# Graph attention layer, then thirty normalised feed-forward rounds per node, with residual

A Trainium2 kernel in Tile, and a series of changes to it. Each change is traced through the code, then its result is given.

The prologue normalises the 6250 node rows, projects them through TensorE into the DRAM table `tab`, and checks from `dst` whether the windowed path applies; `flag` then chooses `fast()` or `slow()`. In `fast()`, each group of 28 edge tiles gathers rows by indirect DMA, forms a softmax with running maxima from two scans, and accumulates weighted rows in the PSUM tile `agg` before storing them to `par`. Units of up to four node tiles run in lanes as generators: each adds the residual and then does thirty rounds of `ffn_front` (ScalarE and VectorE) and `ffn_back` (transposes and matmuls). `attend` yields 14 times a group, and lane steps are traced between its parts. Order comes from the tracked reads and writes of each tile and from the slots of each tag, which are handed on only after a tile's last access.

## The inputs

The reference program's inputs, by name, type and shape:

~~~text
x: float32 [6250, 256]
src: int32 [206250]
dst: int32 [206250]
L0_gnn_W: float32 [256, 256]
L0_gnn_att_src: float32 [4, 64]
L0_gnn_att_dst: float32 [4, 64]
L0_gnn_bias: float32 [256]
L0_ffn_ln_w: float32 [256]
L0_ffn_ln_b: float32 [256]
L0_ffn_W: float32 [256, 256]
L0_ffn_b: float32 [256]
~~~

## The kernel

This version passes the check below.

~~~python
from contextlib import ExitStack
import concourse.bass as bass
import concourse.tile as tile
from concourse import mybir
from concourse.bass import ds
F32 = mybir.dt.float32
BF16 = mybir.dt.bfloat16
I32 = mybir.dt.int32
AF = mybir.ActivationFunctionType
ALU = mybir.AluOpType
AX = mybir.AxisListType
PSUM = bass.MemoryType.PSUM
DRAM = bass.MemoryType.DRAM
P = 128
C = 256
NH = 4
HD = 64
HW = HD + 2
ROW = NH * HW
EPS = 1e-5
SLOPE = 0.2
N_ITERS = 30
SUBT = 7
GS = 4
GT = SUBT * GS
WIN = 32
BIG = 1e30
PAD_DST = 20000.0
LANES = 4
HEAD = [2, 2]
TAIL = [2, 2, 1]
STEPS = [1]
RS_C = 1.835255410905403e-20
def win_layout(ratio):
    return [max(0, min(WIN - 14, round((P * k + P / 2) / ratio + 0.5 - 7))) for k in range(SUBT)]
def gnn_ffn(tc, x, src, dst, gw, att_s, att_d, gbias, lnw, lnb, fw, fb, out):
    nc = tc.nc
    ctx = ExitStack()
    N = x.shape[0]
    E = src.shape[0]
    NT = -(-E // P)
    NSUB = -(-NT // SUBT)
    NG = -(-NSUB // GS)
    NB = -(-NG * GT // P)
    NTN = -(-N // P)
    n0s = [min(P * t, N - P) for t in range(NTN)]
    ratio = E / N
    CK = win_layout(ratio)
    WW = 14
    NPAD = N + WIN
    tiles_of = [list(range(SUBT * s, min(SUBT * s + SUBT, NT))) for s in range(NSUB)]
    cp = ctx.enter_context(tc.tile_pool(name="const", bufs=1))
    dp = ctx.enter_context(tc.tile_pool(name="dram", bufs=1, space=DRAM))
    tab = dp.tile([N, ROW], F32, name="tab")
    nd3 = dp.tile([NPAD, 24], BF16, name="nd3")
    par = [dp.tile([NPAD, ROW], F32, name=f"par{i}") for i in range(2)]
    smd = dp.tile([NB * P + 2, P], F32, name="smd")
    dld = dp.tile([NSUB, SUBT * P], BF16, name="dld")
    x1d = dp.tile([NTN, P, C], F32, name="x1d")
    ident = cp.tile([P, P], F32, name="ident")
    nc.gpsimd.memset(ident, 0.0)
    nc.gpsimd.affine_select(out=ident, in_=ident, pattern=[[-1, P]], compare_op=ALU.not_equal, fill=1.0, base=0, channel_multiplier=1)
    ones = cp.tile([P, P], F32, name="ones")
    nc.gpsimd.memset(ones, 1.0)
    inv = cp.tile([P, P], F32, name="inv")
    nc.gpsimd.memset(inv, 1.0 / C)
    ninv = cp.tile([P, P], F32, name="ninv")
    nc.gpsimd.memset(ninv, -1.0 / C)
    iow_i = cp.tile([P, WW], I32, name="iow_i")
    nc.gpsimd.iota(iow_i, pattern=[[1, WW]], base=0, channel_multiplier=0)
    iow = cp.tile([P, WW], BF16, name="iow")
    nc.vector.tensor_copy(iow, iow_i)
    iop_i = cp.tile([P, 1], I32, name="iop_i")
    nc.gpsimd.iota(iop_i, pattern=[[0, 1]], base=0, channel_multiplier=1)
    iop2 = cp.tile([P, 1], I32, name="iop2")
    nc.vector.tensor_scalar(iop2, iop_i, WIN - 1, None, ALU.bitwise_and)
    iop = cp.tile([P, 1], F32, name="iop")
    nc.vector.tensor_copy(iop, iop2)
    gb = cp.tile([P, C], F32, name="gb")
    nc.sync.dma_start(gb, gbias.rearrange("(o c) -> o c", o=1).to_broadcast([P, C]))
    srcT = cp.tile([P, NB * P], I32, name="srcT")
    loc = cp.tile([P, NSUB * SUBT], BF16, name="loc")
    d0i = cp.tile([1, NSUB], I32, name="d0i")
    wext = cp.tile([P, 2, ROW + NH], F32, name="wext")
    wq = cp.tile([P, 2, C], F32, name="wq")
    nd8 = cp.tile([P, NTN, 8], F32, name="nd8")
    flag_i = cp.tile([1, 1], I32, name="flag_i")
    def rsqrt(pool, ve, k, tag):
        w = pool.tile([P, k], F32, name=f"{tag}w", tag=f"{tag}w")
        a = pool.tile([P, k], F32, name=f"{tag}a", tag=f"{tag}a")
        nc.vector.tensor_scalar(w.bitcast(I32), ve.bitcast(I32), 1, 0x7FFFFFFF, ALU.logical_shift_right, ALU.bitwise_xor)
        nc.vector.tensor_scalar(w, w, RS_C, None, ALU.mult)
        for _ in range(3):
            nc.vector.tensor_tensor(a, w, w, ALU.mult)
            nc.vector.scalar_tensor_tensor(a, a, -0.5, ve, ALU.mult, ALU.mult)
            nc.vector.scalar_tensor_tensor(w, a, 1.5, w, ALU.add, ALU.mult)
        return w
    with tc.tile_pool(name="pro1", bufs=1) as p1, tc.tile_pool(name="pro2", bufs=2) as p2, \
            tc.tile_pool(name="props", bufs=2, space=PSUM) as pp:
        w0 = p1.tile([P, 2, C], F32, name="w0")
        nc.sync.dma_start(w0, gw.rearrange("(k p) c -> p k c", p=P))
        asb = p1.tile([P, C], F32, name="asb")
        nc.sync.dma_start(asb, att_s.rearrange("h f -> (h f)").rearrange("(o c) -> o c", o=1).to_broadcast([P, C]))
        adb = p1.tile([P, C], F32, name="adb")
        nc.sync.dma_start(adb, att_d.rearrange("h f -> (h f)").rearrange("(o c) -> o c", o=1).to_broadcast([P, C]))
        for k in range(2):
            v = wext[:, k, 0:ROW].rearrange("p (h w) -> p h w", w=HW)
            nc.vector.tensor_copy(v[:, :, 0:HD], w0[:, k, :].rearrange("p (h f) -> p h f", f=HD))
            nc.vector.memset(v[:, :, HD:HD + 1], 0.0)
            for b, o in ((asb, v[:, :, HD + 1:HW]), (adb, wext[:, k, ROW:ROW + NH].unsqueeze(2))):
                m = p2.tile([P, C], F32, name="wm")
                nc.vector.tensor_tensor(m, w0[:, k, :], b, ALU.mult)
                nc.vector.tensor_reduce(o, m.rearrange("p (h f) -> p h f", f=HD), AX.X, ALU.add)
        XB = 8
        for t0 in range(0, NTN, XB):
            ts_ = list(range(t0, min(t0 + XB, NTN)))
            xb = p2.tile([P, XB, C], F32, name="xb")
            full = [t for t in ts_ if P * (t + 1) <= N]
            if full:
                nc.sync.dma_start(xb[:, :len(full), :], x[P * full[0]:P * (full[-1] + 1), :].rearrange("(t p) c -> p t c", p=P))
            if len(full) < len(ts_):
                nc.sync.dma_start(xb[:, len(full), :], x[N - P:N, :])
            st = p2.tile([P, XB, 6], F32, name="st")
            mv = p2.tile([P, XB, 2], F32, name="mv")
            for j in range(len(ts_)):
                nc.vector.bn_stats(st[:, j, :], xb[:, j, :])
                nc.vector.bn_aggr(mv[:, j, :], st[:, j, :])
            k = len(ts_)
            ve = p2.tile([P, XB], F32, name="ve")
            nc.vector.tensor_scalar(ve[:, :k], mv[:, :k, 1], EPS, None, ALU.add)
            r = rsqrt(p2, ve[:, :k], k, "pr")
            for j, t in enumerate(ts_):
                g = p2.tile([P, C], F32, name="g")
                nc.vector.tensor_scalar(g, xb[:, j, :], mv[:, j, 0:1], r[:, j:j + 1], ALU.subtract, ALU.mult)
                gt_ps = pp.tile([P, 2, P], F32, name="gt_ps")
                for c in range(2):
                    nc.tensor.transpose(gt_ps[:, c, :], g[:, c * P:(c + 1) * P], ident)
                gt = p2.tile([P, 2, P], F32, name="gt")
                nc.scalar.copy(gt, gt_ps)
                h_ps = pp.tile([P, ROW + NH], F32, name="h_ps")
                for c in range(2):
                    nc.tensor.matmul(h_ps, gt[:, c, :], wext[:, c, :], start=(c == 0), stop=(c == 1))
                ht = p2.tile([P, ROW], F32, name="ht")
                nc.scalar.copy(ht, h_ps[:, 0:ROW])
                hv = ht.rearrange("p (h w) -> p h w", w=HW)
                nc.gpsimd.memset(hv[:, :, HD:HD + 1], 1.0)
                nc.vector.tensor_copy(nd8[:, t, 0:NH], h_ps[:, ROW:ROW + NH])
                nc.vector.tensor_copy(nd8[:, t, NH:8], hv[:, :, HD + 1])
                nc.sync.dma_start(tab[n0s[t]:n0s[t] + P, :], ht)
        nb3 = p1.tile([P, NTN, 3, 8], BF16, name="nb3")
        rem = p1.tile([P, NTN, 8], F32, name="rem")
        nc.vector.tensor_copy(nb3[:, :, 0, :], nd8)
        nc.vector.tensor_tensor(rem, nd8, nb3[:, :, 0, :], ALU.subtract)
        nc.vector.tensor_copy(nb3[:, :, 1, :], rem)
        nc.vector.tensor_tensor(rem, rem, nb3[:, :, 1, :], ALU.subtract)
        nc.vector.tensor_copy(nb3[:, :, 2, :], rem)
        nf = N // P
        nc.sync.dma_start(nd3[0:nf * P, :].rearrange("(t p) v -> p t v", p=P), nb3[:, :nf, :, :].rearrange("p t a v -> p t (a v)"))
        if nf < NTN:
            o = nf * P - (N - P)
            nc.sync.dma_start(nd3[nf * P:N, :], nb3[o:P, nf, :, :].rearrange("p a v -> p (a v)"))
        zb = p1.tile([P, 24], BF16, name="zb")
        nc.vector.memset(zb, 0.0)
        nc.sync.dma_start(nd3[N:NPAD, :], zb[0:WIN, :])
        zt = p1.tile([P, 4 * ROW], F32, name="zt")
        nc.gpsimd.memset(zt, 0.0)
        for d in par:
            q = NPAD // (4 * P)
            for i in range(q):
                nc.sync.dma_start(d[4 * P * i:4 * P * (i + 1), :].rearrange("(p k) r -> p (k r)", p=P), zt)
            for a in range(4 * P * q, NPAD, P):
                b = min(a + P, NPAD)
                nc.sync.dma_start(d[a:b, :], zt[0:b - a, 0:ROW])
        fwn = p1.tile([P, 2, C], F32, name="fwn")
        nc.sync.dma_start(fwn, fw.rearrange("(k p) c -> p k c", p=P))
        lnc = p1.tile([P, 2, 2], F32, name="lnc")
        nc.sync.dma_start(lnc[:, 0, :], lnw.rearrange("(k p) -> p k", p=P))
        nc.sync.dma_start(lnc[:, 1, :], lnb.rearrange("(k p) -> p k", p=P))
        fbr = p1.tile([1, C], F32, name="fbr")
        nc.sync.dma_start(fbr, fb.rearrange("(o c) -> o c", o=1))
        wt = p1.tile([P, 2, C], F32, name="wt")
        for kc in range(2):
            wt_ps = pp.tile([P, C], F32, name="wt_ps")
            for kd in range(2):
                nc.tensor.transpose(wt_ps[:, kd * P:(kd + 1) * P], fwn[:, kd, kc * P:(kc + 1) * P], ident)
            nc.vector.tensor_copy(wt[:, kc, :], wt_ps)
            nc.vector.tensor_scalar(wq[:, kc, :], wt[:, kc, :], lnc[:, 0, kc:kc + 1], None, ALU.mult)
        kb_ps = pp.tile([P, C], F32, name="wt_ps")
        for kc in range(2):
            lbb = p2.tile([P, P], F32, name="lbb")
            nc.vector.tensor_scalar(lbb, inv, lnc[:, 1, kc:kc + 1], None, ALU.mult)
            nc.tensor.matmul(kb_ps, lbb, wt[:, kc, :], start=(kc == 0), stop=False)
            nc.tensor.matmul(kb_ps, ninv, wq[:, kc, :], start=False, stop=False)
        nc.tensor.matmul(kb_ps, inv[0:1, :], fbr, start=False, stop=True)
        for kc in range(2):
            nc.vector.tensor_tensor(wq[:, kc, :], wq[:, kc, :], kb_ps, ALU.add)
        def load_rows(a, pad, nm):
            r_i = p1.tile([P, NB, P], I32, name=f"{nm}_i")
            nfb = E // (P * P)
            nc.gpsimd.memset(r_i[:, nfb:NB, :], int(pad))
            if nfb:
                nc.sync.dma_start(r_i[:, :nfb, :], a[0:nfb * P * P].rearrange("(b p j) -> p b j", p=P, j=P))
            rest = E - nfb * P * P
            fr = rest // P
            if fr:
                nc.sync.dma_start(r_i[0:fr, nfb, :], a[nfb * P * P:nfb * P * P + fr * P].rearrange("(p j) -> p j", j=P))
            if rest % P:
                nc.sync.dma_start(r_i[fr:fr + 1, nfb, 0:rest % P], a[nfb * P * P + fr * P:E].rearrange("(o j) -> o j", o=1))
            r_f = p1.tile([P, NB, P], F32, name=f"{nm}_f")
            nc.vector.tensor_copy(r_f, r_i)
            return r_f
        sf = load_rows(src, 0, "src")
        df = load_rows(dst, PAD_DST, "dst")
        dstT = p1.tile([P, NB * P], F32, name="dstT")
        for b in range(NB):
            for f, o in ((sf, srcT), (df, dstT)):
                tp = pp.tile([P, P], F32, name="gt_ps")
                nc.tensor.transpose(tp, f[:, b, :], ident)
                nc.vector.tensor_copy(o[:, b * P:(b + 1) * P], tp)
        d0f = p1.tile([1, NSUB], F32, name="d0f")
        nc.vector.tensor_copy(d0f, dstT[0:1, 0:NSUB * SUBT].rearrange("o (s k) -> o s k", k=SUBT)[:, :, 0])
        nc.vector.tensor_copy(d0i, d0f)
        d0_ps = pp.tile([P, NSUB], F32, name="h_ps")
        nc.tensor.matmul(d0_ps, ones[0:1, :], d0f, start=True, stop=True)
        d0b = p1.tile([P, NSUB], F32, name="d0b")
        nc.scalar.copy(d0b, d0_ps)
        lv = loc.rearrange("p (s k) -> p s k", k=SUBT)
        dv = dstT[:, 0:NSUB * SUBT].rearrange("p (s k) -> p s k", k=SUBT)
        for k in range(SUBT):
            nc.vector.scalar_tensor_tensor(lv[:, :, k], dv[:, :, k], float(-CK[k]), d0b, ALU.add, ALU.subtract)
        rowb = p1.tile([1, NB * P + 1], F32, name="rowb")
        nc.vector.memset(rowb[:, 0:1], -1.0)
        nc.sync.dma_start(rowb[:, 1:NB * P + 1], dstT[P - 1:P, :])
        l1 = p1.tile([P, NB, 1], F32, name="l1")
        l1_ps = pp.tile([P, NB], F32, name="h_ps")
        for b in range(NB):
            nc.tensor.matmul(l1_ps[:, b:b + 1], rowb[0:1, b * P:(b + 1) * P], ones[0:1, 0:1], start=True, stop=True)
        nc.vector.tensor_copy(l1[:, :, 0], l1_ps)
        sm = p1.tile([P, NB, P], F32, name="sm")
        nc.vector.tensor_tensor(sm[:, :, 1:P], df[:, :, 1:P], df[:, :, 0:P - 1], ALU.is_equal)
        nc.vector.tensor_tensor(sm[:, :, 0:1], df[:, :, 0:1], l1, ALU.is_equal)
        nc.vector.tensor_scalar(sm, sm, 2 * BIG, -BIG, ALU.mult, ALU.add)
        nc.sync.dma_start(smd[1:NB * P + 1, :].rearrange("(b p) j -> p b j", p=P), sm)
        edge = p1.tile([1, P], F32, name="edge")
        nc.vector.memset(edge, -BIG)
        nc.sync.dma_start(smd[0:1, :], edge)
        nc.sync.dma_start(smd[NB * P + 1:NB * P + 2, :], edge)
        for s0 in range(0, NSUB, P):
            s1 = min(s0 + P, NSUB)
            dl_i = p2.tile([P, SUBT * P], I32, name="dl_i")
            fl = min(s1, E // (SUBT * P))
            if fl < s1:
                nc.gpsimd.memset(dl_i, int(PAD_DST))
            if fl > s0:
                nc.sync.dma_start(dl_i[0:fl - s0, :], dst[s0 * SUBT * P:fl * SUBT * P].rearrange("(p j) -> p j", j=SUBT * P))
            if fl < s1:
                nc.sync.dma_start(dl_i[fl - s0:fl - s0 + 1, 0:E - fl * SUBT * P], dst[fl * SUBT * P:E].rearrange("(o j) -> o j", o=1))
            dl_f = p2.tile([P, SUBT * P], F32, name="dl_f")
            nc.vector.tensor_copy(dl_f[:s1 - s0], dl_i[:s1 - s0])
            dl_b = p2.tile([P, SUBT * P], BF16, name="dl_b")
            nc.vector.tensor_scalar(dl_b[:s1 - s0], dl_f[:s1 - s0], dl_f[:s1 - s0, 0:1], None, ALU.subtract)
            nc.sync.dma_start(dld[s0:s1, :], dl_b[:s1 - s0])
        slack = p1.tile([P, 8], F32, name="slack")
        nc.vector.memset(slack, 1.0)
        dif = p1.tile([P, NB, P - 1], F32, name="dif")
        nc.vector.tensor_tensor(dif, df[:, :, 1:P], df[:, :, 0:P - 1], ALU.subtract)
        nc.vector.tensor_reduce(slack[:, 0:1], dif, AX.XY, ALU.min)
        row = p1.tile([1, NB * P], F32, name="row")
        nc.vector.tensor_tensor(row, dstT[0:1, :], rowb[:, 0:NB * P], ALU.subtract)
        nc.vector.tensor_reduce(slack[0:1, 1:2], row, AX.X, ALU.min)
        nc.vector.tensor_tensor(row[:, 1:NT], dstT[0:1, 1:NT], rowb[:, 0:NT - 1], ALU.subtract)
        nc.vector.tensor_reduce(slack[0:1, 2:3], row[:, 1:NT], AX.X, ALU.min)
        nc.vector.tensor_scalar(slack[0:1, 2:3], slack[0:1, 2:3], -1.0, None, ALU.add)
        mm = p1.tile([P, 4], F32, name="mm")
        nc.vector.memset(mm, 0.0)
        lastp = E - (NT - 1) * P
        nc.vector.tensor_reduce(mm[:, 0:1], loc[:, 0:NT - 1], AX.X, ALU.min)
        nc.vector.tensor_reduce(mm[:, 1:2], loc[:, 0:NT - 1], AX.X, ALU.max)
        nc.vector.tensor_copy(mm[0:lastp, 2:3], loc[0:lastp, NT - 1:NT])
        nc.vector.tensor_copy(slack[:, 3:4], mm[:, 0:1])
        nc.vector.tensor_scalar(slack[:, 4:5], mm[:, 1:2], -1.0, float(WW - 1), ALU.mult, ALU.add)
        nc.vector.tensor_scalar(mm[:, 3:4], mm[:, 2:3], -1.0, float(WW - 1), ALU.mult, ALU.add)
        nc.vector.tensor_tensor(slack[:, 5:6], mm[:, 2:3], mm[:, 3:4], ALU.min)
        nc.vector.tensor_tensor(row[:, 0:NSUB - 2], d0f[:, 2:NSUB], d0f[:, 0:NSUB - 2], ALU.subtract)
        nc.vector.tensor_reduce(slack[0:1, 6:7], row[:, 0:NSUB - 2], AX.X, ALU.min)
        nc.vector.tensor_scalar(slack[0:1, 6:7], slack[0:1, 6:7], float(-WIN), None, ALU.add)
        lin_i = p1.tile([1, NSUB], I32, name="lin_i")
        nc.gpsimd.iota(lin_i, pattern=[[1, NSUB]], base=-2, channel_multiplier=0)
        nc.vector.tensor_copy(row[:, 0:NSUB], lin_i)
        nc.vector.scalar_tensor_tensor(row[:, 0:NSUB], row[:, 0:NSUB], -SUBT * P / ratio, d0f, ALU.mult, ALU.add)
        nc.vector.tensor_reduce(slack[0:1, 7:8], row[:, 0:NSUB], AX.X, ALU.min)
        smin = p1.tile([P, 1], F32, name="smin")
        nc.vector.tensor_reduce(smin, slack, AX.X, ALU.min)
        nc.vector.tensor_scalar(smin, smin, 0.0, None, ALU.is_lt)
        fl_ps = pp.tile([1, 1], F32, name="h_ps")
        nc.tensor.matmul(fl_ps, ones[:, 0:1], smin, start=True, stop=True)
        nc.vector.tensor_copy(flag_i, fl_ps)
    behind = [min(NSUB, int(P * (t + 1) * ratio / (SUBT * P)) + 3) for t in range(NTN)]
    def natural(pool, rows, z0, x1):
        pe = pool.tile([P, ROW], F32, name="pe")
        po = pool.tile([P, ROW], F32, name="po")
        hn = pool.tile([P, ROW], F32, name="hn")
        xt = pool.tile([P, C], F32, name="xt")
        nc.sync.dma_start(pe, par[0][rows, :])
        nc.sync.dma_start(po, par[1][rows, :])
        nc.sync.dma_start(hn, tab[rows, :])
        nc.sync.dma_start(xt, x[rows, :])
        nc.vector.tensor_tensor(pe, pe, po, ALU.add)
        pv = pe.rearrange("p (h w) -> p h w", w=HW)
        hv = hn.rearrange("p (h w) -> p h w", w=HW)
        q = pool.tile([P, 4, NH], F32, name="q")
        den, num = pv[:, :, HD], pv[:, :, HD + 1]
        nc.vector.tensor_scalar(q[:, 0, :], den, 1e-30, None, ALU.max)
        nc.vector.reciprocal(q[:, 0, :], q[:, 0, :])
        nc.vector.tensor_scalar(q[:, 1, :], den, 1e-30, None, ALU.is_lt)
        nc.vector.tensor_tensor(q[:, 0, :], q[:, 0, :], num, ALU.mult)
        nc.vector.tensor_tensor(q[:, 0, :], q[:, 0, :], q[:, 1, :], ALU.max)
        nc.vector.tensor_tensor(q[:, 2, :], den, q[:, 0, :], ALU.add)
        nc.vector.reciprocal(q[:, 2, :], q[:, 2, :])
        av = po[:, 0:C].rearrange("p (h f) -> p h f", f=HD)
        nc.vector.tensor_tensor(av, hv[:, :, 0:HD], q[:, 0, :].unsqueeze(2).to_broadcast([P, NH, HD]), ALU.mult)
        nc.vector.tensor_tensor(av, av, pv[:, :, 0:HD], ALU.add)
        nc.vector.tensor_tensor(av, av, q[:, 2, :].unsqueeze(2).to_broadcast([P, NH, HD]), ALU.mult)
        nc.vector.tensor_tensor(po[:, 0:C], po[:, 0:C], gb, ALU.add)
        nc.vector.scalar_tensor_tensor(x1, po[:, 0:C], 0.0, xt, ALU.max, ALU.add)
        st = pool.tile([P, 6], F32, name="nst")
        mv = pool.tile([P, 2], F32, name="nmv")
        nc.vector.bn_stats(st, x1)
        nc.vector.bn_aggr(mv, st)
        ve = pool.tile([P, 1], F32, name="nve")
        nc.vector.tensor_scalar(ve, mv[:, 1:2], EPS, None, ALU.add)
        r = rsqrt(pool, ve, 1, "nr")
        nc.vector.tensor_scalar(z0, x1, mv[:, 0:1], r, ALU.subtract, ALU.mult)
    def ffn_front(lane, w, z):
        pool, ln = lane
        s = pool.tile([P, w, C], F32, name="s", tag=f"s{ln}")
        st = pool.tile([P, w, 6], F32, name="fst", tag=f"st{ln}")
        mv = pool.tile([P, w, 2], F32, name="fmv", tag=f"mv{ln}")
        for a in range(0, w, 2):
            b, zh = min(a + 2, w), z[a // 2]
            nc.scalar.activation(s[:, a:b, :], zh, AF.Tanh)
            nc.vector.scalar_tensor_tensor(s[:, a:b, :], s[:, a:b, :], 0.01, zh, ALU.mult, ALU.add)
            nc.scalar.activation(s[:, a:b, :], s[:, a:b, :], AF.Silu)
            for j in range(a, b):
                nc.vector.bn_stats(st[:, j, :], s[:, j, :])
                nc.vector.bn_aggr(mv[:, j, :], st[:, j, :])
        ve = pool.tile([P, w], F32, name="fve", tag=f"ve{ln}")
        nc.vector.tensor_scalar(ve, mv[:, :, 1], EPS, None, ALU.add)
        r = rsqrt(pool, ve, w, f"fr{ln}")
        cc = pool.tile([P, w], F32, name="fcc", tag=f"cc{ln}")
        nc.vector.tensor_tensor(cc, mv[:, :, 0], r, ALU.mult)
        nc.vector.tensor_scalar(cc, cc, -1.0, 1.0, ALU.mult, ALU.add)
        return s, r, cc
    def ffn_back(lane, psum, w, s, r, cc):
        pool, ln = lane
        outs = []
        for a in range(0, w, 2):
            n = min(2, w - a)
            tp = psum.tile([P, 2, 2, P], F32, name="tp")
            for j in range(a, a + n):
                nc.scalar.activation(s[:, j, :], s[:, j, :], AF.Identity, scale=r[:, j:j + 1], bias=cc[:, j:j + 1])
                for c in range(2):
                    nc.tensor.transpose(tp[:, c, j - a, :], s[:, j, c * P:(c + 1) * P], ident)
            gt = pool.tile([P, 2, 2, P], F32, name="fgt", tag=f"gt{ln}_{a}")
            nc.scalar.copy(gt[:, :, :n, :], tp[:, :, :n, :])
            zp = psum.tile([P, 2, C], F32, name="zp")
            for j in range(n):
                for c in range(2):
                    nc.tensor.matmul(zp[:, j, :], gt[:, c, j, :], wq[:, c, :], start=(c == 0), stop=(c == 1))
            outs.append(zp[:, :n, :])
        return outs
    def fast():
        with ExitStack() as fx:
            pool = lambda nm, bufs, **kw: fx.enter_context(tc.tile_pool(name=nm, bufs=bufs, **kw))
            hp = pool("hp", 3)
            g1 = pool("g1", 1)
            g2 = pool("g2", 2)
            np_ = pool("np", 2)
            fp = pool("fp", 1)
            ps_f = pool("ps_f", 2, space=PSUM)
            ps_a = pool("ps_a", 2, space=PSUM)
            ps_m = pool("ps_m", 2, space=PSUM)
            sws = []
            for i in range(2):
                sw = g1.tile([P, GT, NH, WIN], F32, name=f"sw{i}")
                nc.gpsimd.memset(sw, 0.0)
                sws.append(sw)
            zrow = g1.tile([1, ROW], BF16, name="zrow")
            nc.vector.memset(zrow, 0.0)
            groups = []
            for g in range(NG):
                groups.append([t for t in range(GT * g, min(GT * g + GT, NT))])
            hs, As = {}, {}
            ad_last, st_last = [], []
            def queued(last, f, *args):
                if len(last) >= 8:
                    with tc.issue_after(last[-8].ins):
                        last.append(f(*args))
                else:
                    last.append(f(*args))
            def gather(g):
                h = hp.tile([P, GT, ROW], F32, name="h")
                for i, t in enumerate(groups[g]):
                    nc.gpsimd.indirect_dma_start(out=h[:, i, :], out_offset=None, in_=tab[:, :], in_offset=bass.IndirectOffsetOnAxis(ap=srcT[:, t:t + 1], axis=0))
                hs[g] = h
            def attend(g):
                tl = groups[g]
                nt = len(tl)
                subs = [s for s in range(GS * g, min(GS * g + GS, NSUB))]
                ns = len(subs)
                h = hs[g]
                hv = h.rearrange("p t (h w) -> p h t w", w=HW)
                ad = g2.tile([P, 24], BF16, name="ad")
                dl = g2.tile([P, SUBT * P], BF16, name="dl")
                def load_ad(q, s):
                    v = nc.sync.value_load(d0i[0:1, s:s + 1], min_val=0, max_val=N - 1)
                    return nc.sync.dma_start(ad[WIN * q:WIN * (q + 1), :], nd3[ds(v, WIN), :])
                for q, s in enumerate(subs):
                    queued(ad_last, load_ad, q, s)
                    nc.sync.dma_start(dl[WIN * q:WIN * (q + 1), :], dld[s:s + 1, :].to_broadcast([WIN, SUBT * P]))
                ot = g2.tile([P, SUBT * P], BF16, name="ot")
                nc.vector.tensor_scalar(ot[:WIN * ns], dl[:WIN * ns], iop[:WIN * ns], None, ALU.is_equal)
                a = g2.tile([P, NH, GT + 2], F32, name="a")
                As[g] = a
                if nt < GT or g == NG - 1:
                    nc.vector.memset(a, 0.0)
                if g == 0:
                    nc.vector.memset(a[:, :, 0:1], 0.0)
                else:
                    nc.vector.tensor_copy(a[:, :, 0], As[g - 1][:, :, GT])
                nc.vector.tensor_copy(a[:, :, 1:1 + nt], hv[:, :, :nt, HD + 1])
                if g + 1 < NG:
                    nc.vector.tensor_copy(a[:, :, GT + 1], hs[g + 1].rearrange("p t (h w) -> p h t w", w=HW)[:, :, 0, HD + 1])
                yield
                sm_g = g2.tile([P, 3 * P + 1], F32, name="sm_g")
                r0 = GT * g
                for hh in range(NH):
                    base = smd[r0:r0 + GT, :]
                    nc.sync.dma_start(sm_g[GT * hh:GT * (hh + 1), :], bass.AP(tensor=base.tensor, offset=base.offset, ap=[[P, GT], [1, 3 * P + 1]]))
                R = NH * GT
                at = ps_m.tile([P, 3, P], F32, name="m")
                for i in range(3):
                    ac = g2.tile([P, NH, GT], F32, name="ac")
                    nc.vector.tensor_copy(ac, a[:, :, i:i + GT])
                    nc.tensor.transpose(at[:R, i, :], ac.rearrange("p h t -> p (h t)"), ident)
                yield
                fw_ = g1.tile([P, 2 * P], F32, name="fw_")
                bw_ = g1.tile([P, 2 * P], F32, name="bw_")
                nc.vector.tensor_tensor_scan(fw_[:R, :], sm_g[:R, 0:2 * P], at[:R, 0:2, :].rearrange("p a b -> p (a b)"), -BIG, ALU.min, ALU.max)
                nc.vector.tensor_tensor_scan(bw_[:R, :][:, ::-1], sm_g[:R, P + 1:3 * P + 1][:, ::-1], at[:R, 1:3, :].rearrange("p a b -> p (a b)")[:, ::-1], -BIG, ALU.min, ALU.max)
                mx_r = g1.tile([P, P], F32, name="mx_r")
                nc.vector.tensor_tensor(mx_r[:R, :], fw_[:R, P:2 * P], bw_[:R, 0:P], ALU.max)
                mt = ps_m.tile([P, NH, GT], F32, name="m")
                nc.tensor.transpose(mt.rearrange("p h t -> p (h t)"), mx_r[:R, :], ident[:R, :R])
                yield
                e8 = g2.tile([P, 8, GT], F32, name="e8")
                for q, s in enumerate(subs):
                    k = len(tiles_of[s])
                    ep = ps_m.tile([P, SUBT, 3, 8], F32, name="m")
                    for j in range(k):
                        nc.tensor.matmul(ep[:, j, :, :].rearrange("p a v -> p (a v)"), ot[WIN * q:WIN * (q + 1), P * j:P * (j + 1)], ad[WIN * q:WIN * (q + 1), :], start=True, stop=True, tile_position=(WIN * q, 0))
                    nc.vector.tensor_reduce(e8[:, :, SUBT * q:SUBT * q + k].rearrange("p v t -> p t v"), ep[:, :k, :, :].rearrange("p t a v -> p t v a"), AX.X, ALU.add)
                yield
                z = g2.tile([P, 3, NH, GT], F32, name="z")
                zz = z[:, :, :, :nt]
                own, adst = e8[:, NH:8, :nt], e8[:, 0:NH, :nt]
                nc.vector.tensor_tensor(zz[:, 0], a[:, :, 1:1 + nt], adst, ALU.add)
                nc.vector.tensor_tensor(zz[:, 1], own, adst, ALU.add)
                nc.vector.tensor_tensor(zz[:, 2], mt[:, :, :nt], own, ALU.max)
                nc.vector.tensor_tensor(zz[:, 2], zz[:, 2], adst, ALU.add)
                for i in range(3):
                    nc.vector.scalar_tensor_tensor(zz[:, i], zz[:, i], SLOPE, zz[:, i], ALU.mult, ALU.max)
                yield
                wt_ = g2.tile([P, NH, GT], F32, name="wt_")
                for i in range(2):
                    nc.vector.tensor_tensor(zz[:, i], zz[:, i], zz[:, 2], ALU.subtract)
                nc.scalar.activation(wt_[:, :, :nt], zz[:, 0], AF.Exp)
                nc.scalar.activation(hv[:, :, :nt, HD + 1], zz[:, 1], AF.Exp)
                yield
                oh = g1.tile([P, GT, WW], F32, name="oh")
                nc.vector.tensor_tensor(oh[:, :nt, :], loc[:, tl[0]:tl[0] + nt].unsqueeze(2).to_broadcast([P, nt, WW]), iow.unsqueeze(1).to_broadcast([P, nt, WW]), ALU.is_equal)
                sw = sws[g % 2]
                swq = sw.rearrange("p (q k) h w -> p q k h w", k=SUBT)
                ohq = oh.rearrange("p (q k) w -> p q k w", k=SUBT)
                wq_ = wt_.rearrange("p h (q k) -> p q k h", k=SUBT)
                for k in range(SUBT):
                    n = sum(1 for s in subs if len(tiles_of[s]) > k)
                    if n:
                        nc.vector.tensor_tensor(swq[:, :n, k, :, CK[k]:CK[k] + WW], ohq[:, :n, k, :].unsqueeze(2).to_broadcast([P, n, NH, WW]), wq_[:, :n, k, :].unsqueeze(3).to_broadcast([P, n, NH, WW]), ALU.mult)
                agg = ps_a.tile([P, ROW], F32, name="agg")
                nc.tensor.matmul(agg, zrow[:, 0:P], zrow, start=True, stop=False)
                for k in range(SUBT):
                    yield
                    for hh in range(NH):
                        for q, s in enumerate(subs):
                            kk = len(tiles_of[s])
                            if k < kk:
                                nc.tensor.matmul(agg[WIN * q:WIN * (q + 1), HW * hh:HW * (hh + 1)], sw[:, SUBT * q + k, hh, :], h[:, SUBT * q + k, HW * hh:HW * (hh + 1)], start=False, stop=(k == kk - 1 and hh == NH - 1), tile_position=(0, WIN * q))
                yield
                pg = g2.tile([P, ROW], F32, name="pg")
                nc.scalar.copy(pg[:WIN * ns], agg[:WIN * ns])
                def store(q, s):
                    v = nc.sync.value_load(d0i[0:1, s:s + 1], min_val=0, max_val=N - 1)
                    return nc.sync.dma_start(par[s % 2][ds(v, WIN), :], pg[WIN * q:WIN * (q + 1), :])
                for q, s in enumerate(subs):
                    queued(st_last, store, q, s)
            sizes = []
            left = NTN - sum(HEAD) - sum(TAIL)
            sizes = HEAD + [4] * (left // 4) + ([left % 4] if left % 4 else []) + TAIL if left > 0 else [1] * NTN
            units = []
            for n in sizes:
                a0 = units[-1][-1] + 1 if units else 0
                units.append(list(range(a0, a0 + n)))
            ready = [max(behind[t] - 1 for t in u) // GS for u in units]
            def finish(u, ln):
                ts_ = units[u]
                w = len(ts_)
                z0 = fp.tile([P, w, C], F32, name="z0", tag=f"z0{ln}")
                for j, t in enumerate(ts_):
                    x1 = np_.tile([P, C], F32, name="x1")
                    natural(np_, slice(n0s[t], n0s[t] + P), z0[:, j, :], x1)
                    nc.sync.dma_start(x1d[t], x1)
                    yield
                z = [z0[:, i:min(i + 2, w), :] for i in range(0, w, 2)]
                for it in range(N_ITERS):
                    f = ffn_front((fp, ln), w, z)
                    yield
                    z = ffn_back((fp, ln), ps_f, w, *f)
                    if it + 1 < N_ITERS:
                        yield
                for j, t in enumerate(ts_):
                    x1 = np_.tile([P, C], F32, name="xr")
                    nc.sync.dma_start(x1, x1d[t])
                    nc.vector.tensor_tensor(x1, x1, z[j // 2][:, j % 2, :], ALU.add)
                    o = P * t - n0s[t]
                    nc.sync.dma_start(out[P * t:n0s[t] + P, :], x1[o:, :])
                yield
            lanes = [None] * LANES
            waiting = []
            turn = [0]
            def ffn_step():
                for i in range(LANES):
                    if lanes[i] is None and waiting:
                        lanes[i] = finish(waiting.pop(0), i)
                for _ in range(LANES):
                    i = turn[0]
                    turn[0] = (i + 1) % LANES
                    if lanes[i] is not None:
                        try:
                            next(lanes[i])
                        except StopIteration:
                            lanes[i] = None
                            return ffn_step()
                        return True
                return False
            gather(0)
            nu = 0
            for g in range(NG):
                if g + 1 < NG:
                    gather(g + 1)
                parts = attend(g)
                n = 0
                for _ in parts:
                    for _ in range(STEPS[n % len(STEPS)]):
                        ffn_step()
                    n += 1
                while nu < len(units) and ready[nu] <= g:
                    waiting.append(nu)
                    nu += 1
            while ffn_step():
                pass
    def slow():
        with ExitStack() as fx:
            pool = lambda nm, bufs, **kw: fx.enter_context(tc.tile_pool(name=nm, bufs=bufs, **kw))
            g1 = pool("s1", 1)
            g2 = pool("s2", 2)
            sd = pool("sd", 1, space=DRAM)
            ps_f = pool("ps_f", 2, space=PSUM)
            ps_s = pool("ps_s", 2, space=PSUM)
            mxd = sd.tile([NPAD, NH], F32, name="mxd")
            ndf = sd.tile([NPAD, 8], F32, name="ndf")
            for t in range(NTN):
                o = P * t - n0s[t]
                nc.sync.dma_start(ndf[P * t:n0s[t] + P, :], nd8[o:P, t, :])
                nc.sync.dma_start(mxd[P * t:n0s[t] + P, :], nd8[o:P, t, NH:8])
            z8 = g1.tile([P, 8], F32, name="z8")
            nc.vector.memset(z8, 0.0)
            nc.sync.dma_start(ndf[N:NPAD, :], z8[0:WIN, :])
            nc.sync.dma_start(mxd[N:NPAD, :], z8[0:WIN, 0:NH])
            def edges(e0, n):
                si = g2.tile([P, 1], I32, name="si")
                di = g2.tile([P, 1], I32, name="di")
                if n < P:
                    nc.vector.memset(si, 0)
                    nc.vector.memset(di, N)
                nc.sync.dma_start(si[:n], src[ds(e0, n)].rearrange("(p o) -> p o", o=1))
                nc.sync.dma_start(di[:n], dst[ds(e0, n)].rearrange("(p o) -> p o", o=1))
                dfl = g2.tile([P, 1], F32, name="dfl")
                nc.vector.tensor_copy(dfl, di)
                dfb = g2.tile([P, P], F32, name="dfb")
                nc.vector.tensor_copy(dfb, dfl.to_broadcast([P, P]))
                dp_ = ps_s.tile([P, P], F32, name="sp")
                nc.tensor.transpose(dp_, dfb, ident)
                eq = g2.tile([P, P], F32, name="eq")
                nc.vector.tensor_scalar(eq, dp_, dfl, None, ALU.is_equal)
                h = g2.tile([P, ROW], F32, name="sh")
                nc.gpsimd.indirect_dma_start(out=h, out_offset=None, in_=tab[:, :], in_offset=bass.IndirectOffsetOnAxis(ap=si, axis=0))
                mg = g2.tile([P, NH], F32, name="mg")
                nc.gpsimd.indirect_dma_start(out=mg, out_offset=None, in_=mxd[:, :], in_offset=bass.IndirectOffsetOnAxis(ap=di, axis=0))
                return di, eq, h, h.rearrange("p (h w) -> p h w", w=HW), mg
            def maxima(e0, n):
                di, eq, h, hv, mg = edges(e0, n)
                nc.vector.tensor_scalar(eq, eq, BIG, -BIG, ALU.mult, ALU.add)
                for hh in range(NH):
                    ab = g2.tile([P, P], F32, name="ab")
                    nc.vector.tensor_copy(ab, hv[:, hh, HD + 1:HW].to_broadcast([P, P]))
                    ap_ = ps_s.tile([P, P], F32, name="sp")
                    nc.tensor.transpose(ap_, ab, ident)
                    nc.vector.tensor_tensor(ab, ap_, eq, ALU.add)
                    mh = g2.tile([P, 1], F32, name="mh")
                    nc.vector.tensor_reduce(mh, ab, AX.X, ALU.max)
                    nc.vector.tensor_tensor(mg[:, hh:hh + 1], mg[:, hh:hh + 1], mh, ALU.max)
                nc.gpsimd.indirect_dma_start(out=mxd[:, :], out_offset=bass.IndirectOffsetOnAxis(ap=di, axis=0), in_=mg, in_offset=None)
            def sums(e0, n):
                di, eq, h, hv, mg = edges(e0, n)
                v = g2.tile([P, 8], F32, name="v")
                nc.gpsimd.indirect_dma_start(out=v, out_offset=None, in_=ndf[:, :], in_offset=bass.IndirectOffsetOnAxis(ap=di, axis=0))
                cur = g2.tile([P, ROW], F32, name="cur")
                nc.gpsimd.indirect_dma_start(out=cur, out_offset=None, in_=par[0][:, :], in_offset=bass.IndirectOffsetOnAxis(ap=di, axis=0))
                z = g2.tile([P, 3, NH], F32, name="sz")
                nc.vector.tensor_tensor(z[:, 0], hv[:, :, HD + 1], v[:, 0:NH], ALU.add)
                nc.vector.tensor_tensor(z[:, 1], v[:, NH:8], v[:, 0:NH], ALU.add)
                nc.vector.tensor_tensor(z[:, 2], mg, v[:, 0:NH], ALU.add)
                nc.vector.scalar_tensor_tensor(z, z, SLOPE, z, ALU.mult, ALU.max)
                for i in range(2):
                    nc.vector.tensor_tensor(z[:, i], z[:, i], z[:, 2], ALU.subtract)
                wu = g2.tile([P, 2, NH], F32, name="wu")
                nc.scalar.activation(wu, z[:, 0:2], AF.Exp)
                nc.vector.tensor_copy(hv[:, :, HD + 1], wu[:, 1])
                nc.vector.tensor_tensor(hv, hv, wu[:, 0].unsqueeze(2).to_broadcast([P, NH, HW]), ALU.mult)
                sp = ps_s.tile([P, ROW], F32, name="sp")
                nc.tensor.matmul(sp, eq, h, start=True, stop=True)
                nc.vector.tensor_tensor(cur, cur, sp, ALU.add)
                nc.gpsimd.indirect_dma_start(out=par[0][:, :], out_offset=bass.IndirectOffsetOnAxis(ap=di, axis=0), in_=cur, in_offset=None)
            for step in (maxima, sums):
                with tc.For_i(0, E // P, 1) as i:
                    step(i * P, P)
                if E % P:
                    step(E // P * P, E % P)
            def nodes(n0, first):
                z0 = g2.tile([P, C], F32, name="sz0")
                x1 = g2.tile([P, C], F32, name="sx1")
                natural(g2, ds(n0, P), z0, x1)
                z = [z0.unsqueeze(1)]
                for _ in range(N_ITERS):
                    z = ffn_back((g2, 0), ps_f, 1, *ffn_front((g2, 0), 1, z))
                nc.vector.tensor_tensor(x1, x1, z[0][:, 0, :], ALU.add)
                nc.sync.dma_start(out[ds(n0 + first, P - first), :], x1[first:, :])
            with tc.For_i(0, N // P, 1) as i:
                nodes(i * P, 0)
            if N % P:
                nodes(N - P, P - N % P)
    flag = nc.values_load(flag_i[0:1, 0:1], min_val=0, max_val=P)
    with tc.If(flag < 1) as cmp:
        fast()
    with cmp.Else():
        slow()
    ctx.close()
_INS = ['x', 'src', 'dst', 'L0_gnn_W', 'L0_gnn_att_src', 'L0_gnn_att_dst', 'L0_gnn_bias', 'L0_ffn_ln_w', 'L0_ffn_ln_b', 'L0_ffn_W', 'L0_ffn_b']
_OUTS = [((6250, 256), 'float32')]
def kernel(**inputs):
    import numpy as _np
    import concourse.bacc as _bacc
    import concourse.tile as _tile
    from concourse import mybir as _mybir
    from concourse.bass_utils import run_bass_kernel_spmd as _run
    nc = _bacc.Bacc("TRN2", target_bir_lowering=False, num_devices=1)
    arrays, args = {}, []
    for name in _INS:
        a = _np.ascontiguousarray(inputs[name])
        arrays[f"in_{name}_dram"] = a
        args.append(nc.dram_tensor(f"in_{name}_dram", a.shape, _mybir.dt.from_np(a.dtype), kind="ExternalInput").ap())
    for i, (shape, dtype) in enumerate(_OUTS):
        dt = _mybir.dt.from_np(_np.dtype(dtype))
        args.append(nc.dram_tensor(f"out_{i}_dram", shape, dt, kind="ExternalOutput").ap())
    with _tile.TileContext(nc) as tc:
        gnn_ffn(tc, *args)
    r = _run(nc, [arrays], core_ids=[0])
    got = tuple(r.results[0][f"out_{i}_dram"] for i in range(len(_OUTS)))
    return got[0]
~~~

## The check

Each version is built for the chip and then run in the instruction-level simulator with its race detector on. The run must end, and the outputs must be finite and agree with the reference within bounds. A version can fail by a data race (a PSUM bank conflict among them), a semaphore race, a deadlock, NaN or inf, wrong values, a read of memory that it has not written, or a refusal by the build. The simulator fills memory that was never written with NaN and refuses most reads of bytes that still belong to an earlier tile. Tile gives a tile its slot at its first write; tiles of one tag take their slots in the order in which the code first writes them, while other ready work may be reordered; a deadlock over slots is found when the kernel is built.

## Change 1, to the kernel above

~~~diff
--- before.py
+++ after.py
@@ -377,9 +377,9 @@
             g2 = pool("g2", 2)
             np_ = pool("np", 2)
             fp = pool("fp", 1)
-            ps_f = pool("ps_f", 2, space=PSUM)
-            ps_a = pool("ps_a", 2, space=PSUM)
-            ps_m = pool("ps_m", 2, space=PSUM)
+            ps_f = pool("ps_f", 1, space=PSUM)
+            ps_a = pool("ps_a", 1, space=PSUM)
+            ps_m = pool("ps_m", 1, space=PSUM)
             sws = []
             for i in range(2):
                 sw = g1.tile([P, GT, NH, WIN], F32, name=f"sw{i}")
~~~

The change gives the PSUM pools `ps_f`, `ps_a` and `ps_m` in `fast()` one buffer per tag where each had two. Two things are to be checked: whether each `zp` half held in `outs` can be read and freed without waiting on a later tile of its tag, and whether `mt` can have its last read before an `ep` tile needs the slot of tag `m`.

A unit of four tiles writes two `zp` tiles, for `a` = 0 and 2, into one slot. The first is read by the add into `xr` after the last round, and before that by the lane's next `ffn_front`, whose Tanh needs the slot of `s{ln}`. The old `s` leaves that slot after its transposes into both `tp` tiles, and each `tp` is freed by the copy into `gt`. Nothing there touches the second `zp`, so the first is read, freed and followed.

Tag `m` is written in the order `at`, `mt`, then one `ep` for each entry of `subs`. `at` leaves after the two scans, and `mt` takes the only slot at its transpose. The one read of `mt` is `nc.vector.tensor_tensor(zz[:, 2], mt[:, :, :nt], own, ALU.max)`, where `own` is `e8[:, NH:8, :nt]`.

`e8` is written by the `tensor_reduce` over `ep`, and the first matmul into `ep` needs a slot of `m`. There is one slot and `mt` holds it. `mt` waits for `e8`, `e8` waits for `ep`, and `ep` waits for `mt`: the circle closes in group 0.

Verdict: it deadlocks.

Result: the version deadlocked.

~~~text
DeadlockException: Deadlock detected!
Tile agg_2127 (needed by I-2128, InstMatmult from kernel.py::491) is waiting for a slot of tag 'agg' (without tag= or offset=, a tile's tag is its name) of pool 'ps_a' (bufs=1); all of that tag's slots are held by agg_1752.
Tile oh_2118 (needed by I-2119, InstTensorTensor from kernel.py::481) is waiting for a slot of tag 'oh' (without tag= or offset=, a tile's tag is its name) of pool 'g1' (bufs=1); all of that tag's slots are held by oh_1743.
Tile ad_2368 (needed by I-2379, InstDMACopy from kernel.py::417) is waiting for a slot of tag 'ad' (without tag= or offset=, a tile's tag is its name) of pool 'g2' (bufs=2); all of that tag's slots are held by ad_1618, ad_1993.
[cut]
~~~

## Change 2, to the kernel above

~~~diff
--- before.py
+++ after.py
@@ -26,7 +26,7 @@
 WIN = 32
 BIG = 1e30
 PAD_DST = 20000.0
-LANES = 4
+LANES = 3
 HEAD = [2, 2]
 TAIL = [2, 2, 1]
 STEPS = [1]
@@ -356,14 +356,14 @@
         outs = []
         for a in range(0, w, 2):
             n = min(2, w - a)
-            tp = psum.tile([P, 2, 2, P], F32, name="tp")
+            tp = psum.tile([P, 2, 2, P], F32, name="tp", tag=f"ps{ln}_{a}")
             for j in range(a, a + n):
                 nc.scalar.activation(s[:, j, :], s[:, j, :], AF.Identity, scale=r[:, j:j + 1], bias=cc[:, j:j + 1])
                 for c in range(2):
                     nc.tensor.transpose(tp[:, c, j - a, :], s[:, j, c * P:(c + 1) * P], ident)
             gt = pool.tile([P, 2, 2, P], F32, name="fgt", tag=f"gt{ln}_{a}")
             nc.scalar.copy(gt[:, :, :n, :], tp[:, :, :n, :])
-            zp = psum.tile([P, 2, C], F32, name="zp")
+            zp = psum.tile([P, 2, C], F32, name="zp", tag=f"ps{ln}_{a}")
             for j in range(n):
                 for c in range(2):
                     nc.tensor.matmul(zp[:, j, :], gt[:, c, j, :], wq[:, c, :], start=(c == 0), stop=(c == 1))
~~~

The change runs three lanes instead of four and puts `tp` and `zp` in `ffn_back` under one tag per lane and half, `ps{ln}_{a}`. Two things are to be checked: whether all tags of `ps_f`, `ps_a` and `ps_m`, times their buffers, fit the eight PSUM banks, and whether `tp` and `zp` of one tag can follow each other without a circular wait.

By the Trainium skill's "PSUM — Partial Sum Buffer", a partition has eight banks of 2 KiB. `tp` and `zp` each fill one. `agg` and `m` take a bank each, doubled by two buffers: four. That leaves four for `ps_f`, or two tags.

N = 6250 makes 49 tiles in units of 2, 2, ten times 4, 2, 2, 1. A unit of four creates `a` = 0 and 2 in its lane, which is two tags; any second lane adds a third. `d0_ps` is one matmul output, so `NSUB` is at most 512, and tiles 46 and 47 are ready at most two groups before tile 48: 28 steps at 14 yields a group. Their unit needs 62, so it is unfinished when the last unit enters `waiting`, and a second lane is in use. Three tags cost six banks of `ps_f`; with `agg` and `m` that is at least ten.

Within a tag, `tp` is freed by the `gt` copy and `zp` by the next `ffn_front` or the final add, so no circle forms. The space for `ps_f` is what is missing.

Verdict: the build refuses it.

Result: the version was refused by the build.

~~~text
ValueError: Not enough space for pool "ps_f" with 20 kb per partition, max_allocated=0 in MemoryType.PSUM. There was 8 banks left
  Pool allocated at kernel.py:374
  line 687, in kernel: gnn_ffn(tc, *args)
  line 668, in gnn_ffn: ctx.close()
~~~

## Change 3, to the kernel above

~~~diff
--- before.py
+++ after.py
@@ -26,11 +26,13 @@
 WIN = 32
 BIG = 1e30
 PAD_DST = 20000.0
-LANES = 4
+LANES = 3
 HEAD = [2, 2]
 TAIL = [2, 2, 1]
-STEPS = [1]
-RS_C = 1.835255410905403e-20
+FINE = False
+STEPS = [0, 0, 1]
+RS_MAGIC = 1596981248.0
+RS_POLY = [0.37418390662493006, -1.7963570254925305, 3.5196584026575093, -3.6469664549243257, 2.5494812654037435]
 def win_layout(ratio):
     return [max(0, min(WIN - 14, round((P * k + P / 2) / ratio + 0.5 - 7))) for k in range(SUBT)]
 def gnn_ffn(tc, x, src, dst, gw, att_s, att_d, gbias, lnw, lnb, fw, fb, out):
@@ -87,13 +89,15 @@
     flag_i = cp.tile([1, 1], I32, name="flag_i")
     def rsqrt(pool, ve, k, tag):
         w = pool.tile([P, k], F32, name=f"{tag}w", tag=f"{tag}w")
-        a = pool.tile([P, k], F32, name=f"{tag}a", tag=f"{tag}a")
-        nc.vector.tensor_scalar(w.bitcast(I32), ve.bitcast(I32), 1, 0x7FFFFFFF, ALU.logical_shift_right, ALU.bitwise_xor)
-        nc.vector.tensor_scalar(w, w, RS_C, None, ALU.mult)
-        for _ in range(3):
-            nc.vector.tensor_tensor(a, w, w, ALU.mult)
-            nc.vector.scalar_tensor_tensor(a, a, -0.5, ve, ALU.mult, ALU.mult)
-            nc.vector.scalar_tensor_tensor(w, a, 1.5, w, ALU.add, ALU.mult)
+        h = pool.tile([P, k], F32, name=f"{tag}h", tag=f"{tag}h")
+        p = pool.tile([P, k], F32, name=f"{tag}p", tag=f"{tag}p")
+        nc.vector.tensor_scalar(w.bitcast(I32), ve.bitcast(I32), -0.5, RS_MAGIC, ALU.mult, ALU.add)
+        nc.vector.tensor_tensor(h, w, w, ALU.mult)
+        nc.vector.tensor_tensor(h, h, ve, ALU.mult)
+        nc.vector.tensor_scalar(p, h, RS_POLY[0], None, ALU.mult)
+        for c in RS_POLY[1:-1]:
+            nc.vector.scalar_tensor_tensor(p, p, c, h, ALU.add, ALU.mult)
+        nc.vector.scalar_tensor_tensor(w, p, RS_POLY[-1], w, ALU.add, ALU.mult)
         return w
     with tc.tile_pool(name="pro1", bufs=1) as p1, tc.tile_pool(name="pro2", bufs=2) as p2, \
             tc.tile_pool(name="props", bufs=2, space=PSUM) as pp:
@@ -356,14 +360,14 @@
         outs = []
         for a in range(0, w, 2):
             n = min(2, w - a)
-            tp = psum.tile([P, 2, 2, P], F32, name="tp")
+            tp = psum.tile([P, 2, 2, P], F32, name="tp", tag=f"ps{ln}_{a}")
             for j in range(a, a + n):
                 nc.scalar.activation(s[:, j, :], s[:, j, :], AF.Identity, scale=r[:, j:j + 1], bias=cc[:, j:j + 1])
                 for c in range(2):
                     nc.tensor.transpose(tp[:, c, j - a, :], s[:, j, c * P:(c + 1) * P], ident)
             gt = pool.tile([P, 2, 2, P], F32, name="fgt", tag=f"gt{ln}_{a}")
             nc.scalar.copy(gt[:, :, :n, :], tp[:, :, :n, :])
-            zp = psum.tile([P, 2, C], F32, name="zp")
+            zp = psum.tile([P, 2, C], F32, name="zp", tag=f"ps{ln}_{a}")
             for j in range(n):
                 for c in range(2):
                     nc.tensor.matmul(zp[:, j, :], gt[:, c, j, :], wq[:, c, :], start=(c == 0), stop=(c == 1))
@@ -377,9 +381,9 @@
             g2 = pool("g2", 2)
             np_ = pool("np", 2)
             fp = pool("fp", 1)
-            ps_f = pool("ps_f", 2, space=PSUM)
-            ps_a = pool("ps_a", 2, space=PSUM)
-            ps_m = pool("ps_m", 2, space=PSUM)
+            ps_f = pool("ps_f", 1, space=PSUM)
+            ps_a = pool("ps_a", 1, space=PSUM)
+            ps_m = pool("ps_m", 1, space=PSUM)
             sws = []
             for i in range(2):
                 sw = g1.tile([P, GT, NH, WIN], F32, name=f"sw{i}")
@@ -432,6 +436,14 @@
                 if g + 1 < NG:
                     nc.vector.tensor_copy(a[:, :, GT + 1], hs[g + 1].rearrange("p t (h w) -> p h t w", w=HW)[:, :, 0, HD + 1])
                 yield
+                e8 = g2.tile([P, 8, GT], F32, name="e8")
+                for q, s in enumerate(subs):
+                    k = len(tiles_of[s])
+                    ep = ps_m.tile([P, SUBT, 3, 8], F32, name="m")
+                    for j in range(k):
+                        nc.tensor.matmul(ep[:, j, :, :].rearrange("p a v -> p (a v)"), ot[WIN * q:WIN * (q + 1), P * j:P * (j + 1)], ad[WIN * q:WIN * (q + 1), :], start=True, stop=True, tile_position=(WIN * q, 0))
+                    nc.vector.tensor_reduce(e8[:, :, SUBT * q:SUBT * q + k].rearrange("p v t -> p t v"), ep[:, :k, :, :].rearrange("p t a v -> p t v a"), AX.X, ALU.add)
+                yield
                 sm_g = g2.tile([P, 3 * P + 1], F32, name="sm_g")
                 r0 = GT * g
                 for hh in range(NH):
@@ -452,14 +464,6 @@
                 nc.vector.tensor_tensor(mx_r[:R, :], fw_[:R, P:2 * P], bw_[:R, 0:P], ALU.max)
                 mt = ps_m.tile([P, NH, GT], F32, name="m")
                 nc.tensor.transpose(mt.rearrange("p h t -> p (h t)"), mx_r[:R, :], ident[:R, :R])
-                yield
-                e8 = g2.tile([P, 8, GT], F32, name="e8")
-                for q, s in enumerate(subs):
-                    k = len(tiles_of[s])
-                    ep = ps_m.tile([P, SUBT, 3, 8], F32, name="m")
-                    for j in range(k):
-                        nc.tensor.matmul(ep[:, j, :, :].rearrange("p a v -> p (a v)"), ot[WIN * q:WIN * (q + 1), P * j:P * (j + 1)], ad[WIN * q:WIN * (q + 1), :], start=True, stop=True, tile_position=(WIN * q, 0))
-                    nc.vector.tensor_reduce(e8[:, :, SUBT * q:SUBT * q + k].rearrange("p v t -> p t v"), ep[:, :k, :, :].rearrange("p t a v -> p t v a"), AX.X, ALU.add)
                 yield
                 z = g2.tile([P, 3, NH, GT], F32, name="z")
                 zz = z[:, :, :, :nt]
@@ -524,7 +528,8 @@
                 z = [z0[:, i:min(i + 2, w), :] for i in range(0, w, 2)]
                 for it in range(N_ITERS):
                     f = ffn_front((fp, ln), w, z)
-                    yield
+                    if FINE:
+                        yield
                     z = ffn_back((fp, ln), ps_f, w, *f)
                     if it + 1 < N_ITERS:
                         yield
~~~

The change rewrites `rsqrt` as a seed and polynomial, uses three lanes with `ps{ln}_{a}` tags, single-buffers PSUM, moves `e8` earlier and thins the interleaving. Two things are to be checked: whether the `RS_MAGIC` seed and `RS_POLY` give `ve` to the power -0.5 within bounds, and whether every tile in tags `m` and `ps{ln}_{a}` can be freed before its successor's first write.

`RS_MAGIC` is 0x5F300000, exact in fp32. The Trainium skill's "VectorE: DVE Perf Modes" says that integer operands are converted to fp32, so the seed's bits are the constant minus half the bits of `ve`, rounded. Over two binades of `ve` this puts `w*w*ve` between 0.875 and 0.993. `h` is computed from the rounded `w`, so the seed's rounding cancels. The Horner chain gives 1.0690450 at 0.875 and 1.0050378 at 0.99, which are `h` to the power -0.5 to seven decimals; times `w` that is `ve` to -0.5.

Tag `m` now runs each `ep`, then `at`, then `mt` through one slot. Each `ep` is freed by its `tensor_reduce` and `at` by the two scans. `mt` is read against `own`, whose `e8` is already complete.

In `ps{ln}_{a}`, the `gt` copy frees `tp` and `zp` follows. The lane's next `ffn_front`, or its final add, reads `zp` before another `tp` can be filled. Three lanes with two halves make six banks, and `agg` and `m` make eight.

Verdict: it passes the check.

Result: the version passed the check.

## Change 4, on top of change 3

~~~diff
--- before.py
+++ after.py
@@ -360,14 +360,14 @@
         outs = []
         for a in range(0, w, 2):
             n = min(2, w - a)
-            tp = psum.tile([P, 2, 2, P], F32, name="tp", tag=f"ps{ln}_{a}")
+            tp = psum.tile([P, 2, 2, P], F32, name="tp")
             for j in range(a, a + n):
                 nc.scalar.activation(s[:, j, :], s[:, j, :], AF.Identity, scale=r[:, j:j + 1], bias=cc[:, j:j + 1])
                 for c in range(2):
                     nc.tensor.transpose(tp[:, c, j - a, :], s[:, j, c * P:(c + 1) * P], ident)
             gt = pool.tile([P, 2, 2, P], F32, name="fgt", tag=f"gt{ln}_{a}")
             nc.scalar.copy(gt[:, :, :n, :], tp[:, :, :n, :])
-            zp = psum.tile([P, 2, C], F32, name="zp", tag=f"ps{ln}_{a}")
+            zp = psum.tile([P, 2, C], F32, name="zp")
             for j in range(n):
                 for c in range(2):
                     nc.tensor.matmul(zp[:, j, :], gt[:, c, j, :], wq[:, c, :], start=(c == 0), stop=(c == 1))
@@ -381,9 +381,9 @@
             g2 = pool("g2", 2)
             np_ = pool("np", 2)
             fp = pool("fp", 1)
-            ps_f = pool("ps_f", 1, space=PSUM)
-            ps_a = pool("ps_a", 1, space=PSUM)
-            ps_m = pool("ps_m", 1, space=PSUM)
+            ps_f = pool("ps_f", 2, space=PSUM)
+            ps_a = pool("ps_a", 2, space=PSUM)
+            ps_m = pool("ps_m", 2, space=PSUM)
             sws = []
             for i in range(2):
                 sw = g1.tile([P, GT, NH, WIN], F32, name=f"sw{i}")
@@ -528,8 +528,7 @@
                 z = [z0[:, i:min(i + 2, w), :] for i in range(0, w, 2)]
                 for it in range(N_ITERS):
                     f = ffn_front((fp, ln), w, z)
-                    if FINE:
-                        yield
+                    yield
                     z = ffn_back((fp, ln), ps_f, w, *f)
                     if it + 1 < N_ITERS:
                         yield
~~~

The change returns `tp` and `zp` to tags shared by all lanes, gives the three PSUM pools two buffers again, and always yields between `ffn_front` and `ffn_back`. Two things are to be checked: whether the tags of `ps_f`, `ps_a` and `ps_m` fit the eight banks, and whether a lane's `zp` halves can be read and freed while other lanes wait for that tag.

`tp` is 2 x 2 x 128 fp32 values and `zp` 2 x 256, so each fills a 2 KiB bank; two tags with two buffers take four. `agg` is 264 values wide, and the widest tile of `m` is `at` with 384, so each takes one bank, doubled to two. The sum is 4 + 2 + 2 = 8 banks.

A four-tile unit puts its two `zp` halves in both slots of tag `zp`. They are read by the same lane's next `ffn_front`, which writes `s{ln}`. That slot is freed once the old `s` has been transposed into `tp`, and each `tp` is freed by the copy into `gt{ln}_{a}`. The previous `gt` there was last read by matmuls into `zp` tiles that come earlier in code order.

No step of this chain needs a `zp` that comes later in code order. After the last round, the add into `xr` reads the halves, and those lines follow the last `ffn_back` without a yield. So the earliest `zp` in code order can always be read and freed, and the waiting lanes receive its slot in turn.

Verdict: it passes the check.

Result: the version passed the check.

## Change 5, to the kernel above

~~~diff
--- before.py
+++ after.py
@@ -26,7 +26,7 @@
 WIN = 32
 BIG = 1e30
 PAD_DST = 20000.0
-LANES = 4
+LANES = 3
 HEAD = [2, 2]
 TAIL = [2, 2, 1]
 STEPS = [1]
@@ -356,14 +356,14 @@
         outs = []
         for a in range(0, w, 2):
             n = min(2, w - a)
-            tp = psum.tile([P, 2, 2, P], F32, name="tp")
+            tp = psum.tile([P, 2, 2, P], F32, name="tp", tag=f"ps{ln}_{a}")
             for j in range(a, a + n):
                 nc.scalar.activation(s[:, j, :], s[:, j, :], AF.Identity, scale=r[:, j:j + 1], bias=cc[:, j:j + 1])
                 for c in range(2):
                     nc.tensor.transpose(tp[:, c, j - a, :], s[:, j, c * P:(c + 1) * P], ident)
             gt = pool.tile([P, 2, 2, P], F32, name="fgt", tag=f"gt{ln}_{a}")
             nc.scalar.copy(gt[:, :, :n, :], tp[:, :, :n, :])
-            zp = psum.tile([P, 2, C], F32, name="zp")
+            zp = psum.tile([P, 2, C], F32, name="zp", tag=f"ps{ln}_{a}")
             for j in range(n):
                 for c in range(2):
                     nc.tensor.matmul(zp[:, j, :], gt[:, c, j, :], wq[:, c, :], start=(c == 0), stop=(c == 1))
@@ -377,9 +377,9 @@
             g2 = pool("g2", 2)
             np_ = pool("np", 2)
             fp = pool("fp", 1)
-            ps_f = pool("ps_f", 2, space=PSUM)
-            ps_a = pool("ps_a", 2, space=PSUM)
-            ps_m = pool("ps_m", 2, space=PSUM)
+            ps_f = pool("ps_f", 1, space=PSUM)
+            ps_a = pool("ps_a", 1, space=PSUM)
+            ps_m = pool("ps_m", 1, space=PSUM)
             sws = []
             for i in range(2):
                 sw = g1.tile([P, GT, NH, WIN], F32, name=f"sw{i}")
@@ -432,6 +432,14 @@
                 if g + 1 < NG:
                     nc.vector.tensor_copy(a[:, :, GT + 1], hs[g + 1].rearrange("p t (h w) -> p h t w", w=HW)[:, :, 0, HD + 1])
                 yield
+                e8 = g2.tile([P, 8, GT], F32, name="e8")
+                for q, s in enumerate(subs):
+                    k = len(tiles_of[s])
+                    ep = ps_m.tile([P, SUBT, 3, 8], F32, name="m")
+                    for j in range(k):
+                        nc.tensor.matmul(ep[:, j, :, :].rearrange("p a v -> p (a v)"), ot[WIN * q:WIN * (q + 1), P * j:P * (j + 1)], ad[WIN * q:WIN * (q + 1), :], start=True, stop=True, tile_position=(WIN * q, 0))
+                    nc.vector.tensor_reduce(e8[:, :, SUBT * q:SUBT * q + k].rearrange("p v t -> p t v"), ep[:, :k, :, :].rearrange("p t a v -> p t v a"), AX.X, ALU.add)
+                yield
                 sm_g = g2.tile([P, 3 * P + 1], F32, name="sm_g")
                 r0 = GT * g
                 for hh in range(NH):
@@ -452,14 +460,6 @@
                 nc.vector.tensor_tensor(mx_r[:R, :], fw_[:R, P:2 * P], bw_[:R, 0:P], ALU.max)
                 mt = ps_m.tile([P, NH, GT], F32, name="m")
                 nc.tensor.transpose(mt.rearrange("p h t -> p (h t)"), mx_r[:R, :], ident[:R, :R])
-                yield
-                e8 = g2.tile([P, 8, GT], F32, name="e8")
-                for q, s in enumerate(subs):
-                    k = len(tiles_of[s])
-                    ep = ps_m.tile([P, SUBT, 3, 8], F32, name="m")
-                    for j in range(k):
-                        nc.tensor.matmul(ep[:, j, :, :].rearrange("p a v -> p (a v)"), ot[WIN * q:WIN * (q + 1), P * j:P * (j + 1)], ad[WIN * q:WIN * (q + 1), :], start=True, stop=True, tile_position=(WIN * q, 0))
-                    nc.vector.tensor_reduce(e8[:, :, SUBT * q:SUBT * q + k].rearrange("p v t -> p t v"), ep[:, :k, :, :].rearrange("p t a v -> p t v a"), AX.X, ALU.add)
                 yield
                 z = g2.tile([P, 3, NH, GT], F32, name="z")
                 zz = z[:, :, :, :nt]
~~~

The change uses three lanes, puts `tp` and `zp` under `ps{ln}_{a}`, gives each PSUM pool one buffer, and computes `e8` before the `at` transposes. Two things are to be checked: whether `ep`, `at` and `mt` each have their last read before the next tile of tag `m` needs the slot, and whether the PSUM tags of `fast()` fit the eight banks.

Per group, tag `m` is first written by one `ep` for each entry of `subs`, then by `at`, then by `mt`, all in one slot. An `ep` is filled from `ot` and `ad` and read only by its `tensor_reduce` into `e8`, so each frees the slot for the next. `at` is filled by three transposes of copies of `a` and read only by the two `tensor_tensor_scan` calls.

`mt` is the transpose of `mx_r`, which depends on the scans. Its one read takes `own` from `e8`, and `e8` was completed by the `ep` tiles ahead of it. Nothing that `mt` waits for needs tag `m` again, so the next group's `ep` gets the slot.

`tp`, `zp`, `agg` and every tile of `m` fit one 2 KiB bank each. Three lanes with `a` = 0 and 2 make at most six tags in `ps_f`; with one buffer, 6 + 1 + 1 = 8 banks. Inside a lane tag, the `gt` copy frees `tp`, and the next `ffn_front` or the final add frees `zp` before the following `tp`.

Verdict: it passes the check.

Result: the version passed the check.

## Change 6, on top of change 3

~~~diff
--- before.py
+++ after.py
@@ -528,8 +528,7 @@
                 z = [z0[:, i:min(i + 2, w), :] for i in range(0, w, 2)]
                 for it in range(N_ITERS):
                     f = ffn_front((fp, ln), w, z)
-                    if FINE:
-                        yield
+                    yield
                     z = ffn_back((fp, ln), ps_f, w, *f)
                     if it + 1 < N_ITERS:
                         yield
~~~

The change replaces the conditional yield on `FINE` by an unconditional one, so other work can be traced between `ffn_front` and `ffn_back` of a lane. Two things are to be checked: whether `s`, `r` and `cc` keep their slots in `fp` across that yield, and whether each `zp` is read before the same lane's next `tp` needs the slot of `ps{ln}_{a}`.

`s`, `r` and `cc` lie in `fp` under `s{ln}`, `fr{ln}w` and `cc{ln}`, with one slot each and `ln` the lane's index. Across the new yield, `attend` uses the pools `hp`, `g1`, `g2`, `ps_a` and `ps_m`; other lanes use other `ln`; and `natural` calls `rsqrt` in `np_` under `nr`. The next tiles of the three tags come from this lane's next `ffn_front`, which its generator reaches only after `ffn_back`. There the `AF.Identity` activation reads `r` and `cc`, and the transposes read `s`. A new unit enters the lane only after `StopIteration`. All three keep their slots until used.

In `ps{ln}_{a}`, with one slot, the order is `tp`, `zp`, `tp`, `zp`. The copy into `gt` frees `tp`. `zp` is read by the Tanh and the `scalar_tensor_tensor` of the next `ffn_front`, and the following `tp` is a transpose of the `s` computed from those reads. After the last round the add into `x1` reads `zp`, waiting for no later unit. Each `zp` therefore leaves before the next `tp` is written.

Verdict: it passes the check.

Result: the version passed the check.
